# A change to a kernel

A Trainium2 kernel in raw Bass. Each change is traced through the code before it is run; then its result is given, and at the end why.

## The inputs

From the reference program:

~~~python
kernel_name = 'mk_vit_tower_d2_tok_img768_r4_d709d2'
~~~

The reference program's inputs, by name, type and shape:

~~~text
x: float32 [64, 3, 64, 64]
L0_tok_gamma: float32 [3840]
L0_tok_beta: float32 [3840]
L0_tok_W: float32 [3840, 192]
L0_tok_b: float32 [192]
L0_attn_qkv_w: float32 [576, 192]
L0_attn_qkv_b: float32 [576]
L0_attn_out_w: float32 [192, 192]
L0_attn_out_b: float32 [192]
L0_ffn_router_w: float32 [192, 8]
L0_ffn_router_b: float32 [8]
L0_ffn_w1: float32 [8, 192, 288]
L0_ffn_b1: float32 [8, 288]
L0_ffn_w2: float32 [8, 288, 192]
L0_ffn_b2: float32 [8, 192]
L1_attn_ln1_w: float32 [192]
L1_attn_ln1_b: float32 [192]
L1_attn_ln2_w: float32 [192]
L1_attn_ln2_b: float32 [192]
L1_attn_decay: float32 [192]
L1_attn_first: float32 [192]
L1_attn_Wk_a: float32 [192, 192]
L1_attn_Wv_a: float32 [192, 192]
L1_attn_Wr_a: float32 [192, 192]
L1_attn_Wo_a: float32 [192, 192]
L1_attn_Wk_f: float32 [768, 192]
L1_attn_Wv_f: float32 [192, 768]
L1_attn_Wr_f: float32 [192, 192]
L1_ffn_Wg: float32 [8, 192]
L1_ffn_bg: float32 [8]
L1_ffn_Wqkv: float32 [576, 192]
L1_ffn_bqkv: float32 [576]
L1_ffn_Wproj: float32 [192, 192]
L1_ffn_bproj: float32 [192]
L1_ffn_A: float32 [8, 16, 192]
L1_ffn_ba: float32 [8, 16]
L1_ffn_Bm: float32 [8, 576, 16]
L1_ffn_bb: float32 [8, 576]
~~~

## The kernel

This version passes the check below. Parts that the changes do not touch are left out, as marked.

~~~python
from contextlib import ExitStack
import numpy as np
from concourse import mybir
F32 = mybir.dt.float32
F16 = mybir.dt.float16
ALU = mybir.AluOpType
ACT = mybir.ActivationFunctionType
AX = mybir.AxisListType.X
P = 128
C = 192
CB = C - P
SEQ = 16
NT = 8
TOK = NT * P
HALF = TOK // 2
# ... lines 16 to 19 left out
E = 8
HID = 288
NCH = E * HID // P
# ... lines 23 to 26 left out
WS = 16.0
# ... lines 28 to 30 left out
K_ID = 0
# ... lines 32 to 36 left out
K_N = K_TRI + E * E
C_QB0, C_B1, C_LN1WA, C_LN1WB, C_LN1BA, C_LN1BB, C_LN2WA, C_LN2WB, C_LN2BA, C_LN2BB, C_DECA, C_DECB, \
    C_FIRA, C_FIRB, C_BA, C_QB1 = 0, 5, 23, 24, 25, 26, 27, 28, 29, 30, 31, 32, 33, 34, 35, 36
C_N = 41
# ... lines 41 to 45 left out
    LATE[_name] = _at
    _at += _width
LATE_N = _at
EARLY = {"qkv0": 0, "out0": 3 * C, "router": 4 * C}
EARLY_N = 4 * C + E
FULL_N = 6 * C + 3 * C + 3 * C
# ... lines 52 to 66 stand in the diff
        self.latest, self.count, self.total = {}, {}, 0
    def add(self, name, bank=None, by=None, at=None, counted=True):
        if bank is None:
            bank = self.total % 8
        self.bank[name] = bank
        self.before[name] = self.latest.get(bank)
        self.latest[bank] = name
        by = by or f"bank_free{bank}"
        self.count[by] = at or self.count.get(by, 0) + 1
        self.release[name] = (by, self.count[by])
        if counted:
            self.total += 1
            self.done[name] = self.total
def plan_fills():
# ... lines 81 to 85 left out
        for pr in pairs:
# ... lines 87 to 100 left out
    def attention(a):
        for step, hf in ATTENTION_ORDER:
# ... lines 103 to 115 left out
            elif step in ("values0", "values1"):
                for g in range(4):
                    f.add(("va", a, hf, int(step[-1]), g), by="v_dve_ready" if g % 2 == 0 else "v_act_ready")
                f.add(("vb", a, hf, int(step[-1])), by="v_act_ready")
            else:
                for i in range(4 if step in ("st", "ot") else 2):
                    f.add((step, a, hf, i), by={"st": "st_ready", "pt": "pt_ready", "ot": "os_ready"}.get(step))
    attention(0)
    for u in range(UNITS + 1):
        if u < UNITS:
            for n, _, _ in unit_chunks(u):
                f.add(("h", n), bank=n % 4, by="gelu_ready")
            if u == 0:
# ... lines 129 to 134 stand in the diff
            if u == 2:
                for hf in range(2):
                    f.add(("ct", hf), bank=4 + hf, by="ct_ready")
# ... lines 138 to 146 stand in the diff
    kvr(("k", 0), ("v", 0))
    norm("mix1", (2, 3))
    kvr(("k", 1))
    for b in range(3):
        for i in range(2):
            f.add(("gap", b, i), by="gap_read")
        if b == 0:
            kvr(("k", 2))
        for i in range(3):
            f.add(("over", b, i), by="ew_ready")
# ... lines 157 to 162 left out
    for pr in range(4):
# ... lines 164 to 169 left out
    for pr in range(2):
# ... lines 171 to 173 left out
    for pr in range(2):
        f.add(("kv", 0, pr))
    for pr in range(2):
        f.add(("r", 1, pr), by="tanh_ready")
    for pr in range(2):
# ... lines 179 to 190 left out
def build(nc, tok_x, tok_w, tok_wh, tok_g, tok_bt, tok_b, early, moe1, moe2, moe_b2, late, full, cols, rows, consts,
          out):
    f = plan_fills()
    with ExitStack() as ctx:
        def sb(name, shape, dt=F32):
            return ctx.enter_context(nc.sbuf_tensor(name, shape, dt))
        def sem(name):
            return ctx.enter_context(nc.semaphore(name))
        H = sb("H", [P, NT, C])
        K = sb("K", [P, K_N])
        col = sb("col", [P, C_N])
# ... lines 202 to 226 left out
        b2s = sb("b2s", [E, C])
        T_WORDS = 6144
        T = sb("T", [P, T_WORDS])
        BW = HALF + 1
        RW = 3 * BW
        R = sb("R", [P, 14 * RW])
        Q = sb("Q", [P, 6144])
        PS = ctx.enter_context(nc.psum_tensor("PS", [P, 8, 512], F32))
        def bank(name):
            return PS[:, f.bank[name], :]
        Z = T[:, 0:NT * C].rearrange("p (t n) -> p t n", t=NT)
# ... lines 238 to 255 left out
        m1a = R[:, 16384:16384 + M1].bitcast(F16).rearrange("p (l n) -> p l n", l=2)
        m1b = R[:, 16384 + M1:16384 + 2 * M1].bitcast(F16).rearrange("p (l n) -> p l n", l=2)
        m2 = sb("m2", [P, 2, NCH * C], F16)
# ... lines 259 to 266 left out
        O_hi = Q[:, 5376:5888].bitcast(F16).rearrange("p (t k n) -> p t k n", t=4, k=2)
        O_lo = Q[:, 5888:6144].bitcast(F16).rearrange("p (t n) -> p t n", t=4)
        smx = sb("smx", [P, 2, 3, 2 * NH])
        ranks = [v.rearrange("p (l t e f) -> p l t e f", l=2, t=NT, e=E) for v in (Q[:, 5120:6144], R[:, 20480:21504])]
        ge = [Q[:, 512 * i:512 * i + 512] for i in range(3)]
# ... lines 272 to 277 stand in the diff
        sy_bl = Q[:, 1280:1536].bitcast(F16)
        sy_hi = (sy_ah[:, 0:HALF], sy_bh, sy_ah[:, HALF:TOK])
        sy_lo = (sy_al[:, 0:HALF], sy_bl, sy_al[:, HALF:TOK])
        kfr = [Q[:, 1536 + 512 * i:2048 + 512 * i] for i in range(2)]
        kfs = [R[:, 512 * i:512 + 512 * i] for i in range(2)]
        kfh = Q[:, 3072:4608].bitcast(F16).rearrange("p (m n) -> p m n", m=6)
        kfl = Q[:, 4608:6144].bitcast(F16).rearrange("p (m n) -> p m n", m=6)
        kfh = (kfh, R[:, 8192:9728].bitcast(F16).rearrange("p (m n) -> p m n", m=6))
        kfl = (kfl, R[:, 9728:11264].bitcast(F16).rearrange("p (m n) -> p m n", m=6))
        tr_ = R[:, 2048:2048 + 4 * 2 * C].rearrange("p (r n) -> p r n", r=4)
# ... lines 288 to 301 left out
        loaded = {n: sem("in_" + n) for n in ("consts", "cols", "tokg", "early", "moe", "late", "full", "b2")}
# ... lines 303 to 307 left out
        psum_filled = sem("psum_filled")
        bank_free = [sem(f"bank_free{i}") for i in range(8)]
# ... lines 310 to 326 left out
        wlo = sem("wlo")
# ... lines 328 to 335 left out
        p_ready = sem("p_ready")
        pt_ready = sem("pt_ready")
        os_ready = sem("os_ready")
        ot_ready = sem("ot_ready")
        gate_ready = sem("gate_ready")
# ... lines 341 to 346 stand in the diff
        prod_ready = sem("prod_ready")
        re_ready = sem("re_ready")
        M_ready = sem("M_ready")
        ev_ready = sem("ev_ready")
        ew_ready = sem("ew_ready")
# ... lines 352 to 357 left out
        sq_ready = sem("sq_ready")
        kf_ready = sem("kf_ready")
        tanh_ready = sem("tanh_ready")
        ce_ready = sem("ce_ready")
        hw_ready = sem("hw_ready")
# ... lines 363 to 369 stand in the diff
        moe_pieces = []
        for a in range(0, M1, 576):
            moe_pieces.append((raw_m1a[:, a:a + 576], m1a[:, 0, a:a + 576], m1a[:, 1, a:a + 576], WS))
        for a in range(0, M1, 576):
            moe_pieces.append((raw_m1b[:, a:a + 576], m1b[:, 0, a:a + 576], m1b[:, 1, a:a + 576], WS))
# ... lines 375 to 383 stand in the diff
            late_pieces.append((raw_lb[:, a:b], late_b[:, 0, a:b], late_b[:, 1, a:b], WS))
        FW = 6 * C
        for a, b, s in ((0, 576, WS), (576, FW, WS), (FW, FW + 576, 1.0), (FW + 576, FULL_N, WS)):
            late_pieces.append((raw_f[:, a:b], fullp[:, 0, a:b], fullp[:, 1, a:b], s))
        NM, NL, N1 = len(moe_pieces), len(late_pieces), 2 * M1 // 576
        @block.sync
        def _(sp):
            sp.dma_start(K[:], consts).then_inc(loaded["consts"], 16)
            sp.dma_start(gbt[:, 0:32], tok_g).then_inc(loaded["tokg"], 16)
            sp.dma_start(gbt[:, 32:64], tok_bt).then_inc(loaded["tokg"], 16)
            sp.dma_start(tok_in[0], tok_x[0]).then_inc(x_in[0], 16)
            for k in (3, 0, 4, 1):
                sp.dma_start(raw_w[:, k], tok_w[:, k]).then_inc(tokw_in[k], 16)
            sp.dma_start(tok_in[1], tok_x[1]).then_inc(x_in[1], 16)
            for k in (5, 2):
                sp.dma_start(raw_w[:, k], tok_w[:, k]).then_inc(tokw_in[k], 16)
            sp.dma_start(raw_wh, tok_wh).then_inc(tokw_in[6], 16)
            sp.dma_start(tokb[:], tok_b).then_inc(loaded["cols"], 16)
            sp.dma_start(col[:], cols).then_inc(loaded["cols"], 16)
            sp.dma_start(rowr[:], rows).then_inc(loaded["cols"], 16)
            sp.dma_start(tok_in[2], tok_x[2]).then_inc(x_in[2], 16)
            sp.dma_start(raw_early, early).then_inc(loaded["early"], 16)
            sp.dma_start(b2s[:], moe_b2).then_inc(loaded["b2"], 16)
            for t in range(3, NT):
                sp.wait_ge(tokn_ready, t - 2)
                sp.dma_start(tok_in[t % 3], tok_x[t]).then_inc(x_in[t % 3], 16)
            sp.wait_ge(tokw_ready, 1)
            sp.wait_ge(act_step, 2)
            sp.wait_ge(folded, 3)
            sp.wait_ge(bank_free[f.bank["beta"]], f.release["beta"][1])
# ... lines 414 to 422 stand in the diff
                sp.dma_start(out[:, 2 * pr:2 * pr + 2, :], H[:, 2 * pr:2 * pr + 2, :]).then_inc(out_done, 16)
            sp.wait_ge(out_done, 4 * 16)
        @block.gpsimd
        def _(pool):
            nc.gpsimd.memset(mhalf[:], -0.5)
# ... lines 428 to 432 left out
            def one_over_std(n, t, w=1):
                pool.wait_ge(var_ready, n + 1)
                nc.gpsimd.tensor_scalar(ve[:, t:t + w], mv[:, t:t + w, 1], EPS, None, ALU.add).then_inc(pool_step, 1)
                steps[0] += 1
                pool.wait_ge(pool_step, steps[0])
                nc.gpsimd.tensor_tensor(rstd[:, t:t + w], ve[:, t:t + w], mhalf[:, 0:w], ALU.pow).then_inc(rstd_ready, 1)
            def low_part(n, raw, hi, lo):
                pool.wait_ge(whi, n + 1)
                nc.gpsimd.tensor_tensor(lo, raw, hi, ALU.subtract).then_inc(wlo, 1)
# ... lines 442 to 470 left out
            for t in range(4, NT):
                one_over_std(n, t)
                n += 1
            for i, (raw, hi, lo, _) in enumerate(moe_pieces):
                if i == 11:
                    for t in (0, 2):
                        one_over_std(n, t, 2)
                        n += 1
                low_part(i, raw, hi, lo)
            for t in (4, 6):
                one_over_std(n, t, 2)
# ... lines 482 to 496 stand in the diff
                                        ALU.mult).then_inc(ev_ready, 1)
            def denominator(b):
                pool.wait_ge(ew_ready, 3 * b + 3)
                pool.wait_ge(state_ready, b + 1)
                ef, eb = start(Mf, b), start(Mb, b, 1)
# ... lines 502 to 515 left out
        def _(act):
            hn = [0]
            def filled(name):
                act.wait_ge(psum_filled, f.done[name])
            def x_high(phase, pairs_=range(4)):
                for pr in pairs_:
                    name = ("x", phase, pr)
                    filled(name)
                    nc.scalar.activation(X_hi[:, 2 * pr:2 * pr + 2],
                                         bank(name).rearrange("p (t k n) -> p t k n", t=2, k=2),
                                         ACT.Copy).then_inc(hi_ready, 1)
                    hn[0] += 1
            def tok_norm(t):
                act.wait_ge(nbias_ready, t + 1)
                x, n, s_, b = tok_in[t % 3], tx_n[t % 2], rstd[:, t:t + 1], nbias[:, t % 2:t % 2 + 1]
                nc.scalar.activation(n[:, 0:FEAT], x, ACT.Identity, scale=s_, bias=b).then_inc(tokn_ready, 1)
            act.wait_ge(loaded["tokg"], 32)
# ... lines 533 to 542 left out
            nc.scalar.activation(wf[:, 6], raw_wh[:, 0], ACT.Copy, scale=gbt[:, 30:31]).then_inc(act_step, 1)
            nc.scalar.activation(wf[:, 7], raw_wh[:, 1], ACT.Copy, scale=gbt[:, 31:32]).then_inc(act_step, 1)
            tok_norm(1)
            for t in range(NT):
                for i in range(2):
# ... lines 548 to 551 left out
                    nc.scalar.activation(tx_f[t % 2][:, 4 * i:4 * i + 4, :], bank(name), ACT.Copy).then_inc(
# ... lines 553 to 555 left out
                if t == 0:
                    act.wait_ge(loaded["cols"], 48)
                    nc.scalar.activation(col16[:], col[:], ACT.Copy, scale=WS).then_inc(cols_ready, 1)
                    act.wait_ge(loaded["consts"], 16)
                    nc.scalar.activation(id16[:], K[:, K_ID:K_ID + P], ACT.Copy).then_inc(cols_ready, 1)
                    act.wait_ge(const_ready, 1)
                    for a, b, s_ in ((R_OUT, C, WS * WS), (R_RT, E, WS), (R_PJ, C, WS * WS), (R_GT, E, WS)):
                        nc.scalar.activation(row2[0:1, a:a + b], rowr[:, a:a + b], ACT.Copy,
                                             scale=s_).then_inc(cols_ready, 1)
                if t in (1, 2):
                    act.wait_ge(loaded["early"], 16)
                    w = (early_a, early_b)[t - 1]
                    nc.scalar.activation(w[:, 0, :], raw_early[:, t - 1], ACT.Copy, scale=WS).then_inc(wearly, 1)
                if t in (4, 6):
                    x_high("attn0", (t // 2 - 2,))
            def high_part(raw, hi, lo, scale):
                nc.scalar.activation(hi, raw, ACT.Copy, scale=scale).then_inc(act_step, 1)
                ast[0] += 1
                nc.scalar.activation(raw, raw, ACT.Copy, scale=scale).then_inc(whi, 1)
            ast = [2]
            def x_high_affine(phase, pairs_):
                for pr in pairs_:
                    act.wait_ge(xf_ready, xf[0] + 1)
                    xf[0] += 1
                    nc.scalar.activation(X_hi[:, 2 * pr:2 * pr + 2], xt_f[phase][:, pr], ACT.Copy).then_inc(hi_ready, 1)
                    hn[0] += 1
            xf = [0]
            def attention(a, before, spare=lambda step: None):
                cb = C_QB0 if a == 0 else C_QB1
                def values(hf, hl):
                    for g in (1, 3):
                        name = ("va", a, hf, hl, g)
                        filled(name)
                        nc.scalar.activation(VA[:, hl, 8 * g:8 * g + 8, :],
                                             bank(name).bitcast(F16).rearrange("p (s n) -> p s n", s=8),
                                             ACT.Copy).then_inc(v_act_ready, 1)
                    name = ("vb", a, hf, hl)
                    filled(name)
                    nc.scalar.activation(VB[:, hl], bank(name).bitcast(F16).rearrange("p (s n) -> p s n", s=16),
                                         ACT.Copy).then_inc(v_act_ready, 1)
                for step, hf in ATTENTION_ORDER:
                    if (step, hf) in before:
                        before[step, hf]()
                    if step == "qkv":
# ... lines 600 to 602 left out
                        for i, (s, o, m) in enumerate(SLOTS):
                            name = ("qkv", a, hf, s)
                            filled(name)
                            nc.scalar.activation(pairs[s][0:m, 0, :], bank(name)[0:m], ACT.Identity,
                                                 bias=col16[0:m, cb + i:cb + i + 1]).then_inc(hi_ready, 1)
# ... lines 608 to 614 left out
                    elif step == "pt":
                        for pr in range(2):
                            name = (step, a, hf, pr)
                            filled(name)
                            nc.scalar.activation(PT[:, 0, pr], bank(name)[:, 0:3 * P].rearrange("p (k n) -> p k n", k=3),
                                                 ACT.Copy).then_inc(hi_ready, 1)
                            hn[0] += 1
                    elif step == "ot":
                        for pr in range(2):
                            act.wait_ge(os_ready, 4 * (2 * a + hf) + 2 * pr + 2)
                            ts = slice(2 * pr, 2 * pr + 2)
                            nc.scalar.activation(O_hi[:, ts, 0], OS[:, ts, 0], ACT.Copy).then_inc(act_step, 1)
                            ast[0] += 1
                            nc.scalar.activation(O_hi[0:CB, ts, 1], OS[0:CB, ts, 1], ACT.Copy).then_inc(hi_ready, 1)
# ... lines 629 to 634 left out
            def moe_high(step):
                for _ in range(spare_pieces.get(step, 0)):
                    if mp[0] < NM:
                        if mp[0] in (0, N1):
                            act.wait_ge(loaded["moe"], 16 if mp[0] == 0 else 32)
# ... lines 640 to 642 left out
            lp = [0]
            def late_high():
                if lp[0] < NL:
                    if lp[0] == 0:
                        act.wait_ge(loaded["late"], 16)
                    if lp[0] == 2 * len(late_cuts):
                        act.wait_ge(loaded["full"], 16)
                    high_part(*late_pieces[lp[0]])
                    lp[0] += 1
            for u in range(UNITS):
                for n, c, slot in unit_chunks(u):
                    filled(("h", n))
                    if n >= 3:
                        act.wait_ge(hp_ready, n - 2)
                    b = col[:, C_B1 + c:C_B1 + c + 1]
                    nc.scalar.activation(ge[n % 3], bank(("h", n)), ACT.Gelu, bias=b,
                                         scale=1.0 / WS).then_inc(act_step, 1)
                    ast[0] += 1
                    if u >= 2:
                        filled(("y", u - 2, 1))
                    nc.scalar.activation(hgh[slot], bank(("h", n)), ACT.Gelu, bias=b,
                                         scale=1.0 / WS).then_inc(gelu_ready, 1)
                if u == 0:
                    x_high("moe", (2, 3))
                    act.wait_ge(gmax_ready, 1)
                    nc.scalar.activation(gat[:, 1], gat[:, 1], ACT.Exp).then_inc(exp_ready, 1)
                if u == 3:
                    for hf in range(2):
                        name = ("ct", hf)
# ... lines 672 to 684 stand in the diff
                    dst, fn, sc = {"k": (rK, ACT.Copy, 1 / WS), "v": (rV, ACT.Copy, 1 / WS),
                                   "r": (rT, ACT.Tanh, 0.5 / WS)}[n]
                    filled(name)
                    nc.scalar.activation(start(dst, block), bank(name), fn, scale=sc).then_inc(kvr_ready, 1)
            def decays(b):
                dec = C_DECB if b == 1 else C_DECA
                for i, (e1, e2) in enumerate(((start(E1f, b), start(E2f, b)), (start(E1b, b), start(E2b, b)))):
                    name = ("gap", b, i)
                    filled(name)
                    nc.scalar.activation(e2, bank(name), ACT.Relu, bias=col[:, dec:dec + 1]).then_inc(act_step, 1)
                    ast[0] += 1
                    nc.scalar.activation(e1, bank(name), ACT.Relu, bias=ndec[:, b % 2:b % 2 + 1],
                                         scale=-1.0).then_inc(gap_read, 1)
                    act.wait_ge(act_step, ast[0])
                    nc.scalar.activation(e2, e2, ACT.Exp, scale=-1.0).then_inc(re_ready, 1)
                    act.wait_ge(gap_read, 2 * b + i + 1)
                    nc.scalar.activation(e1, e1, ACT.Exp, scale=-1.0).then_inc(re_ready, 1)
            def weights(b):
                fir = C_FIRB if b == 1 else C_FIRA
                for i, e in enumerate((start(Mf, b), start(Mb, b, 1), start(rK, b))):
# ... lines 705 to 707 left out
                    nc.scalar.activation(e, bank(name), ACT.Exp, bias=u).then_inc(ew_ready, 1)
            def sy_high(b):
                act.wait_ge(sy_ready, 2 * b + 1)
                nc.scalar.activation(sy_hi[b], start(E1b, b), ACT.Copy).then_inc(hi_ready, 1)
# ... lines 712 to 726 left out
            def ffn_high(hf):
                for m in range(6):
# ... lines 729 to 732 left out
                    nc.scalar.activation(kfr[m % 2], bank(("kf", hf, m)), ACT.Relu, scale=1 / WS).then_inc(relu_ready, 1)
# ... lines 734 to 736 left out
            def receptance(hf):
                for pr in range(2):
                    name = ("r", hf, pr)
                    filled(name)
                    nc.scalar.activation(tr_[:, 2 * hf + pr], bank(name)[:, 0:2 * C], ACT.Tanh,
                                         scale=0.5 / WS).then_inc(tanh_ready, 1)
# ... lines 743 to 750 left out
            def gated(hf):
# ... lines 752 to 754 left out
                nc.scalar.activation(ceF[:, sl], bank(name), ACT.Copy).then_inc(ce_ready, 1)
                nc.scalar.activation(cstack[0:E, sl], bank(name)[0:E], ACT.Copy).then_inc(act_step, 1)
                nc.scalar.activation(cstack[64:64 + E, sl], bank(name)[0:E], ACT.Copy).then_inc(hi_ready, 1)
                ast[0] += 1
                act.wait_ge(hw_ready, 2 * hf + 1)
                nc.scalar.activation(hw_hi[:, sl], hwF, ACT.Copy).then_inc(hi_ready, 1)
# ... lines 761 to 767 left out
        def _(dve):
# ... lines 769 to 776 left out
            def filled(name):
                dve.wait_ge(psum_filled, f.done[name])
            def released(name):
                dve.wait_ge(bank_free[f.bank[name]], f.release[name][1])
# ... lines 781 to 785 left out
            dve.wait_ge(loaded["consts"], 16)
# ... lines 787 to 797 left out
            def tok_out(t):
                name = ("tok", t)
                filled(name)
                V.tensor_tensor(H[:, t], bank(name)[:, 0:C], tokb[:], ALU.add).then_inc(bank_free[f.bank[name]], 1)
                dve.wait_ge(bank_free[f.bank[name]], f.release[name][1])
            tok_stats(0)
            dve.wait_ge(loaded["tokg"], 32)
# ... lines 805 to 893 left out
            def attention(a, after_pair):
# ... lines 895 to 956 left out
                def outputs_low(hf):
# ... lines 958 to 963 left out
                    for pr in range(2):
# ... lines 965 to 967 left out
                        V.tensor_tensor(O_hi[64:P, sl, 1], OS[0:CB, sl, 1], O_hi[0:CB, sl, 1],
                                        ALU.subtract).then_inc(ot_ready, 1)
                def project(hf):
                    for pr in range(2):
# ... lines 972 to 974 left out
                        V.scalar_tensor_tensor(H[:, t:t + 2],
                                               bank(name)[:, 0:2 * C].rearrange("p (t n) -> p t n", t=2),
                                               1.0 / (WS * WS), H[:, t:t + 2], ALU.mult,
                                               ALU.add).then_inc(bank_free[f.bank[name]], 1)
# ... lines 979 to 1026 left out
            def gate_logits(name, tiles):
# ... lines 1028 to 1031 left out
                V.tensor_scalar(g[:, 0], lg, 1.0 / WS, None, ALU.mult).then_inc(bank_free[f.bank[name]], 1)
# ... lines 1033 to 1035 left out
                V.tensor_tensor(g[:, 1], g[:, 0], gsum[:, 0, tiles][:, :, None].broadcast_to(small),
                                ALU.subtract).then_inc(gmax_ready, 1)
# ... lines 1038 to 1060 left out
            for t in range(NT):
# ... lines 1062 to 1065 left out
                if t == 0:
                    filled("beta")
                    dve.wait_ge(loaded["cols"], 48)
                    V.tensor_tensor(tokb[:], tokb[:], bank("beta")[:, 0:C], ALU.add).then_inc(bank_free[f.bank["beta"]], 1)
                    released("beta")
                if t == 2:
                    dve.wait_ge(cols_ready, 6)
                    for a, b, s in ((R_OUT, C, WS * WS), (R_RT, E, WS), (R_PJ, C, WS * WS), (R_GT, E, WS)):
                        V.scalar_tensor_tensor(row2[32:33, a:a + b], rowr[:, a:a + b], s, row2[0:1, a:a + b], ALU.mult,
                                               ALU.subtract).then_inc(cols_ready, 1)
                if t in (4, 5):
                    w = (early_a, early_b)[t - 4]
                    dve.wait_ge(wearly, t - 3)
                    V.scalar_tensor_tensor(w[:, 1], raw_early[:, t - 4], WS, w[:, 0], ALU.mult,
                                           ALU.subtract).then_inc(early_low, 1)
# ... lines 1081 to 1083 left out
                if t >= 2:
                    ln_norm(t - 2, H, seen[t - 2], t - 2)
            tok_out(NT - 1)
            seen[NT - 1] = ln_stats(NT - 1, H)
            ln_norm(NT - 2, H, seen[NT - 2], NT - 2)
            x_low("attn0", (2,))
            ln_norm(NT - 1, H, seen[NT - 1], NT - 1)
            xc[0] = NT
            attention(0, lambda pr: None)
            norm_tiles(H, tiles=range(4, 8))
# ... lines 1094 to 1099 stand in the diff
                    x_affine_low("mix1", (0, 1))
                if u < UNITS:
                    for n, _, slot in unit_chunks(u):
                        dve.wait_ge(gelu_ready, n + 1)
                        V.tensor_tensor(hgl[slot], ge[n % 3], hgh[slot], ALU.subtract).then_inc(hp_ready, 1)
                if u == 1:
                    gates(slice(0, NT), False)
                    V.tensor_scalar(gat[:, 5], gat[:, 4], 1.0 / WS, None, ALU.mult).then_inc(gate_ready, 1)
                    dve.wait_ge(gate_ready, 1)
                if u:
                    hf, e = divmod(u - 1, E)
                    for pr in range(2):
                        name = ("y", u - 1, pr)
                        filled(name)
                        if e:
                            released(("y", u - 2, pr))
                        for j in range(2):
                            t = 4 * hf + 2 * pr + j
# ... lines 1118 to 1133 stand in the diff
                    V.tensor_scalar(ndec[:], col[:, C_DECA:C_DECB + 1], -1.0, None, ALU.mult)
                    V.tensor_scalar(negid[:], K[:, K_ID:K_ID + P], -1.0, None, ALU.mult)
                    for b in range(3):
                        w = start(rW0, b)
                        link(V.tensor_scalar(w, w, deca[b], None, ALU.add))
# ... lines 1139 to 1141 left out
                if u == UNITS - 1:
# ... lines 1143 to 1190 left out
            def outputs(b):
                dve.wait_ge(kvr_ready, KVR_ORDER.index(("r", b)) + 1)
                name = ("num", b)
                filled(name)
                V.scalar_tensor_tensor(start(Af, b), start(rT, b), 1.0, bank(name), ALU.add,
                                       ALU.mult).then_inc(bank_free[f.bank[name]], 1)
                released(name)
                name = ("den", b)
                filled(name)
                V.reciprocal(start(E2b, b), bank(name)).then_inc(bank_free[f.bank[name]], 1)
                released(name)
# ... lines 1202 to 1207 stand in the diff
                if t % 2 == 0:
                    name = ("wo", t // 2)
                    filled(name)
                    V.scalar_tensor_tensor(Z[:, t:t + 2], bank(name)[:, 0:2 * C].rearrange("p (t n) -> p t n", t=2),
                                           0.5 / WS, Z[:, t:t + 2], ALU.mult, ALU.add).then_inc(
                                               bank_free[f.bank[name]], 1)
                    released(name)
            norm_tiles(Z, wo_out, range(0, 4))
# ... lines 1216 to 1220 left out
            def ffn_low(hf):
                for m in range(6):
# ... lines 1223 to 1229 left out
                    V.tensor_tensor(kfl[hf][:, m], kfs[m % 2], kfh[hf][:, m], ALU.subtract).then_inc(kf_ready, 1)
            def ffn_out(hf):
                for pr in range(2):
# ... lines 1233 to 1236 left out
                    V.scalar_tensor_tensor(uu[:, pr], tr_[:, 2 * hf + pr], 1.0, bank(name)[:, 0:2 * C], ALU.add,
                                           ALU.mult).then_inc(bank_free[f.bank[name]], 1)
# ... lines 1239 to 1248 left out
            def gates_by_rank(hf):
# ... lines 1250 to 1252 left out
                V.tensor_copy(crep1[:, tiles].rearrange("p t (r e) -> p t r e", e=E),
                              gat[:, 5, tiles][:, :, None, :].broadcast_to([P, 4, 16, E])).then_inc(gate_ready, 1)
            def gated(hf):
# ... lines 1256 to 1258 left out
                V.tensor_tensor(cstack[32:32 + E, sl], bank(name)[0:E], cstack[0:E, sl],
                                ALU.subtract).then_inc(bank_free[f.bank[name]], 1)
# ... lines 1261 to 1268 left out
                V.tensor_tensor(hw_lo[:, sl], hwF, hw_hi[:, sl], ALU.subtract).then_inc(hw_ready, 1)
# ... lines 1270 to 1274 left out
        def _(pe):
            T_ = nc.tensor
            def free(name):
                if f.before[name]:
                    by, count = f.release[f.before[name]]
                    pe.wait_ge(readers[by], count)
            def mm(o, w, x, start, stop):
                return T_.matmul(o, w, x, start=start, stop=stop, skip_group_check=True)
            ident = K[:, K_ID:K_ID + P]
            pe.wait_ge(loaded["consts"], 16)
            pe.wait_ge(loaded["tokg"], 32)
# ... lines 1286 to 1294 left out
            def tok_turn(t):
                pe.wait_ge(tokn_ready, t + 1)
                for i in range(2):
# ... lines 1298 to 1302 left out
                    last.then_inc(psum_filled, 1)
            def tok_product(t):
# ... lines 1305 to 1314 left out
                last.then_inc(psum_filled, 1)
            xc = [0]
            def turn(phase, pairs_=range(4)):
                for pr in pairs_:
# ... lines 1319 to 1329 left out
                    last.then_inc(psum_filled, 1)
            def by_rows(o, wa, wb, col0, m, hf, more=()):
                xa, xb = X_hi[:, 4 * hf:4 * hf + 4, 0], X_hi[:, 4 * hf:4 * hf + 4, 1]
                xl = X_lo[:, 4 * hf:4 * hf + 4]
                s = slice(col0, col0 + m)
                mm(o, wa[:, 0, s], xa, True, False)
                mm(o, wa[:, 0, s], xl, False, False)
                mm(o, wa[:, 1, s], xa, False, False)
                mm(o, wb[:, 0, s], xb, False, False)
                for w, x in more:
                    mm(o, w, x, False, False)
                return mm(o, wb[:, 1, s], xb, False, True)
# ... lines 1342 to 1349 left out
            def attention(a, x_pairs, before):
# ... lines 1351 to 1369 left out
                def scores(hf):
# ... lines 1371 to 1375 left out
                    for pr in range(2):
# ... lines 1377 to 1400 left out
                        last.then_inc(psum_filled, 1)
                def values(hf, hl):
                    pe.wait_ge(bd_ready, 3 * (2 * a + hf) + 3)
                    for g in range(4):
# ... lines 1405 to 1409 left out
                        last.then_inc(psum_filled, 1)
# ... lines 1411 to 1418 left out
                    last.then_inc(psum_filled, 1)
                def turn_scores(hf):
                    for pr in range(2):
# ... lines 1422 to 1426 left out
                        last.then_inc(psum_filled, 1)
                def turn_probabilities(hf):
                    for pr in range(2):
# ... lines 1430 to 1435 left out
                        last.then_inc(psum_filled, 1)
                def outputs(hf):
# ... lines 1438 to 1441 left out
                    for pr in range(2):
# ... lines 1443 to 1455 left out
                        for s in range(8):
# ... lines 1457 to 1461 left out
                            for k, r in ((0, slice(0, CB)), (1, slice(CB, P))):
                                last = mm(ob[k][0:CB, 0, ol], VB[r, 1, i], PT[r, 0, pr, 2, ql], False, True)
                                if s == 7:
                                    last.then_inc(psum_filled, 1)
                def project(hf):
                    c1 = EARLY["out0"] if a == 0 else LATE["proj"]
                    for pr in range(2):
# ... lines 1469 to 1475 left out
                        last.then_inc(psum_filled, 1)
# ... lines 1477 to 1493 left out
            def router(name, tiles, wa, wb, at, bias):
# ... lines 1495 to 1498 left out
                last.then_inc(psum_filled, 1)
            beta((3, 0, 4))
            for t in range(NT + 1):
                if t < NT:
                    tok_turn(t)
                if t == 0:
                    beta((1, 5, 2, 6, 7)).then_inc(psum_filled, 1)
# ... lines 1506 to 1513 left out
            pe.wait_ge(wlo, N1)
            for u in range(UNITS + 1):
                if u < UNITS:
                    for n, c, _ in unit_chunks(u):
                        free(("h", n))
                        by_rows(bank(("h", n)), m1a, m1b, P * c, P, u // E).then_inc(psum_filled, 1)
                if u == 0:
# ... lines 1521 to 1548 stand in the diff
                            name = ("ct", hf)
                            free(name)
                            for i in range(4):
                                last = T_.transpose(bank(name)[0:E, P * i:P * i + P], gat[:, 4, 4 * hf + i], ident)
# ... lines 1553 to 1568 stand in the diff
                    c0 = LATE["kvr"] + C * "kvr".index(n)
                    free(name)
                    if block == 1:
                        for hf in range(2):
                            last = by_rows(bank(name)[64 * hf:64 * hf + 64], late_a, late_b, c0 + P, CB, hf)
                    else:
                        last = by_rows(bank(name), late_a, late_b, c0, P, block // 2)
                    last.then_inc(psum_filled, 1)
# ... lines 1577 to 1581 left out
            def added(name, *terms):
# ... lines 1583 to 1585 left out
                last.then_inc(psum_filled, 1)
# ... lines 1587 to 1599 left out
            kvr(("r", 0), ("r", 1), ("r", 2))
            for b in range(3):
                pe.wait_ge(prod_ready, b + 1)
                pe.wait_ge(num_ready, b + 1)
                added(("num", b), (ident, start(Af, b)), (ident, start(rV, b)), (ident, start(Ab, b, 1)))
# ... lines 1605 to 1610 stand in the diff
                pe.wait_ge(sy_ready, 4 + 2 * (pr // 2))
                for j in range(2):
                    t = 2 * pr + j
                    o = bank(name)[:, C * j:C * j + C]
                    x = slice(P * t, P * t + P)
                    mm(o, sy_ah[:, x], late_a[:, 0, c0], j == 0, False)
                    mm(o, sy_al[:, x], late_a[:, 0, c0], False, False)
                    mm(o, sy_ah[:, x], late_a[:, 1, c0], False, False)
# ... lines 1619 to 1626 left out
                last.then_inc(psum_filled, 1)
            def ffn_keys(hf):
                for m in range(6):
# ... lines 1630 to 1633 left out
                    by_rows(bank(name), late_a, late_b, LATE["kf"] + P * m, P, hf).then_inc(psum_filled, 1)
            def receptance(hf):
                for pr in range(2):
# ... lines 1637 to 1642 left out
                    last.then_inc(psum_filled, 1)
            def ffn_values(hf):
                for pr in range(2):
# ... lines 1646 to 1657 left out
                    last.then_inc(psum_filled, 1)
# ... lines 1659 to 1667 left out
            def gated(hf):
# ... lines 1669 to 1673 left out
                last.then_inc(psum_filled, 1)
                name = ("la", hf)
                free(name)
                by_rows(bank(name), late_a, late_b, LATE["la"], P, hf).then_inc(psum_filled, 1)
# ... lines 1678 to 1714 left out
def kernel(**inputs):
# ... lines 1716 to 1759 left out
    late = two([g["L1_attn_Wk_a"].T, g["L1_attn_Wv_a"].T, g["L1_attn_Wr_a"].T, g["L1_attn_Wo_a"].T, g["L1_attn_Wk_f"].T,
# ... lines 1761 to 1776 left out
    for name, a in (("tok_x", tok_x), ("tok_w", tok_w), ("tok_wh", tok_wh), ("tok_g", tok_g), ("tok_bt", tok_bt),
# ... lines 1778 to 1782 left out
        args.append(nc.dram_tensor(name, a.shape, F32, kind="ExternalInput").ap())
    args.append(nc.dram_tensor("out", (P, NT, C), F32, kind="ExternalOutput").ap())
# ... lines 1785 to 1787 left out
~~~

## The check

Each version is built for the chip and then run in the instruction-level simulator with its race detector on. The run must end, and the outputs must be finite and agree with the reference within bounds. A version can fail by a data race, a semaphore race, a deadlock, NaN or inf, wrong values, a read of memory that it has not written, or a refusal by the build. The simulator fills memory that was never written with NaN and refuses most reads of bytes that still belong to an earlier tile. The race detector takes semaphore waits and drains, with what follows from them, as order. Queue order serves between TensorE's matmuls and transposes, except in the row-tile case below; on another engine it does not order a compute instruction's write after an earlier compute instruction's read, whatever the distance. It also counts as data races, when nothing orders them, two engines on one PSUM bank and 32-partition quadrant, reads included; two matmuls from different row tiles of one tiling mode into one bank and quadrant; and two Pool instructions in which different Q7 cores both read or both write the same 16 partitions, the cores being counted from each operand's start partition. A wait on an engine's compute instruction covers its earlier compute instructions. Most reads of SBUF or PSUM bytes last written under another tensor's name are refused, padding included.

## Change 1, to the kernel above

~~~diff
--- before.py
+++ after.py
@@ -52,15 +52,8 @@
 SLOTS = (("QA", 0, P), ("KA", P, P), ("VA", 2 * P, P), ("KVB", 3 * P, P), ("QB", 4 * P, CB))
 UNITS = 2 * E
 def unit_chunks(u):
-    e = u % E
-    n = 2 * u + u // 4
-    chunks = []
-    if e % 4 == 0:
-        chunks.append((n, 2 * E + e // 4, 4 + u // 4 % 2))
-        n += 1
-    else:
-        n += 1
-    return chunks + [(n + i, 2 * e + i, (2 * u + i) % 4) for i in range(2)]
+    return [(2 * u + i, 2 * (u % E) + i, (2 * u + i) % 4) for i in range(2)]
+LEFT = {4: 0, 7: 1, 10: 2, 13: 3}
 class Fills:
     def __init__(self):
         self.bank, self.before, self.done, self.release = {}, {}, {}, {}
@@ -129,6 +122,9 @@
                 f.add(("x", "moe", 2), bank=4, by="x_ready", at=7)
                 f.add(("x", "moe", 3), bank=5, by="x_ready", at=8)
                 f.add("router0", bank=6)
+            if u in LEFT:
+                f.add(("hl", LEFT[u]), bank=5 + 2 * (u % 2), by="left_gelu")
+                f.add(("g", LEFT[u]), bank=4 + 2 * (u % 2))
         if u:
             for pr in range(2):
                 f.add(("y", u - 1, pr), bank=4 + 2 * ((u - 1) % 2) + pr)
@@ -138,9 +134,9 @@
             if u == UNITS - 1:
                 for pr in range(2):
                     f.add(("x", "mix1", pr), bank=pr, by="xf_ready")
-            if u % E == 0:
+            if u - 2 in LEFT:
                 for pr in range(2):
-                    f.add(("b2", 2 * (u // E - 1) + pr), bank=4 + 2 * (u % 2) + pr)
+                    f.add(("z", LEFT[u - 2], pr), bank=4 + 2 * (u % 2) + pr)
     def kvr(*names):
         for name in names:
             f.add(name, by="kvr_ready")
@@ -272,6 +268,10 @@
         hgh = [Q[:, 1536 + 512 * i:1792 + 512 * i].bitcast(F16) for i in range(6)]
         hgl = [Q[:, 1792 + 512 * i:2048 + 512 * i].bitcast(F16) for i in range(6)]
         ctT = Q[0:E, 4608:5632]
+        sel = T[0:E, 4608:4864].rearrange("p (a n) -> p a n", a=2)
+        glf = [R[:, 512 * i:512 * i + 512] for i in range(2)]
+        glh = [R[:, 1024 + 256 * i:1280 + 256 * i].bitcast(F16) for i in range(2)]
+        gll = [R[:, 1536 + 256 * i:1792 + 256 * i].bitcast(F16) for i in range(2)]
         sy_ah = Q[:, 0:512].bitcast(F16)
         sy_al = Q[:, 512:1024].bitcast(F16)
         sy_bh = Q[:, 1024:1280].bitcast(F16)
@@ -341,6 +341,10 @@
         ct_ready = sem("ct_ready")
         gelu_ready = sem("gelu_ready")
         hp_ready = sem("hp_ready")
+        left_gelu = sem("left_gelu")
+        left_high = sem("left_high")
+        left_low = sem("left_low")
+        sel_ready = sem("sel_ready")
         kvr_ready = sem("kvr_ready")
         mx_ready = sem("mx_ready")
         gap_read = sem("gap_read")
@@ -363,7 +367,7 @@
         h_ready = sem("h_ready")
         readers = {"tokx_ready": tokx_ready, "x_ready": x_ready, "xf_ready": xf_ready, "qkv_ready": qkv_ready,
                    "st_ready": st_ready, "v_dve_ready": v_dve_ready, "v_act_ready": v_act_ready, "pt_ready": pt_ready,
-                   "os_ready": os_ready, "ct_ready": ct_ready, "gelu_ready": gelu_ready,
+                   "os_ready": os_ready, "ct_ready": ct_ready, "gelu_ready": gelu_ready, "left_gelu": left_gelu,
                    "kvr_ready": kvr_ready, "gap_read": gap_read, "ew_ready": ew_ready, "relu_ready": relu_ready, "tanh_ready": tanh_ready, "hw_ready": hw_ready}
         readers.update({f"bank_free{i}": bank_free[i] for i in range(8)})
         block = ctx.enter_context(nc.Block())
@@ -375,9 +379,10 @@
         for a in range(0, NCH * C, 576):
             moe_pieces.append((raw_m2[:, a:a + 576], m2[:, 0, a:a + 576], m2[:, 1, a:a + 576], WS))
         late_pieces = []
-        raw_la = T[:, 0:LATE_N]
-        raw_lb = T[:, LATE_N:2 * LATE_N]
-        raw_f = T[:, 0:FULL_N]
+        RAW = 8208
+        raw_la = R[:, RAW:RAW + LATE_N]
+        raw_lb = R[:, RAW + LATE_N:RAW + 2 * LATE_N]
+        raw_f = R[:, RAW + 2 * LATE_N:RAW + 2 * LATE_N + FULL_N]
         late_cuts = [(a, min(a + 576, LATE_N)) for a in range(0, LATE_N, 576)]
         for a, b in late_cuts:
             late_pieces.append((raw_la[:, a:b], late_a[:, 0, a:b], late_a[:, 1, a:b], WS))
@@ -414,9 +419,8 @@
             sp.dma_start(T[:, 0:2 * M1], moe1).then_inc(loaded["moe"], 16)
             sp.wait_ge(wlo, N1)
             sp.dma_start(raw_m2, moe2).then_inc(loaded["moe"], 16)
-            sp.wait_ge(wlo, NM)
-            sp.dma_start(T[:, 0:2 * LATE_N], late).then_inc(loaded["late"], 16)
-            sp.wait_ge(wlo, NM + 2 * len(late_cuts))
+            sp.wait_ge(psum_filled, f.done["ot", 0, 1, 3])
+            sp.dma_start(R[:, RAW:RAW + 2 * LATE_N], late).then_inc(loaded["late"], 16)
             sp.dma_start(raw_f, full).then_inc(loaded["full"], 16)
             for pr in range(4):
                 sp.wait_ge(h_ready, pr + 1)
@@ -482,15 +486,18 @@
                 n += 1
             for i, (raw, hi, lo, _) in enumerate(late_pieces):
                 low_part(NM + i, raw, hi, lo)
+                if 7 <= i < 11:
+                    t = 2 * (i % 2 == 0)
+                    one_over_std(n, t, 2)
+                    n += 1
             pool.wait_ge(wlo, NM + NL)
             nc.gpsimd.tensor_copy(fullp[64:64 + E, 0, FW + 576:FULL_N],
                                   fullp[64:64 + E, 1, FW + 576:FULL_N]).then_inc(wlo, 1)
             pool.wait_ge(wlo, NM + NL + 1)
-            for hf in range(2):
-                for _ in ("H", "Z"):
-                    for t in (4 * hf, 4 * hf + 2):
-                        one_over_std(n, t, 2)
-                        n += 1
+            for _ in ("H", "Z"):
+                for t in (4, 6):
+                    one_over_std(n, t, 2)
+                    n += 1
             def weighted(b):
                 pool.wait_ge(re_ready, 4 * b + 4)
                 nc.gpsimd.tensor_tensor(EV[:, HALF * b:HALF * b + HALF], start(E2b, b), start(rV, b),
@@ -672,13 +679,24 @@
                         filled(name)
                         nc.scalar.activation(ctT[:, HALF * hf:HALF * (hf + 1)], bank(name)[0:E],
                                              ACT.Copy).then_inc(ct_ready, 1)
+                if u in LEFT:
+                    n = LEFT[u]
+                    filled(("hl", n))
+                    if n >= 2:
+                        act.wait_ge(left_low, n - 1)
+                    c = C_B1 + 2 * E + n % 2
+                    nc.scalar.activation(glf[n % 2], bank(("hl", n)), ACT.Gelu, bias=col[:, c:c + 1],
+                                         scale=1.0 / WS).then_inc(left_gelu, 1)
+                if u - 1 in LEFT:
+                    n = LEFT[u - 1]
+                    act.wait_ge(bank_free[f.bank["g", n]], f.release["g", n][1])
+                    if n >= 2:
+                        filled(("z", n - 2, 1))
+                    nc.scalar.activation(glh[n % 2], glf[n % 2], ACT.Copy).then_inc(left_high, 1)
                 if u > 1:
-                    late_high()
                     late_high()
                 if u == UNITS - 1:
                     x_high_affine("mix1", (0, 1))
-            while lp[0] < NL:
-                late_high()
             def kvr(*names):
                 for name in names:
                     n, block = name
@@ -1094,6 +1112,8 @@
             x_low("moe", (2, 3))
             dve.wait_ge(loaded["b2"], 16)
             link(V.tensor_scalar(b2s[:], b2s[:], WS, None, ALU.mult))
+            V.tensor_copy(sel.rearrange("p a (k r) -> p (a k) r", r=32),
+                          K[0:E, K_ID:K_ID + E][:, :, None].broadcast_to([E, E, 32])).then_inc(sel_ready, 1)
             gate_logits("router0", slice(0, NT))
             for u in range(UNITS + 1):
                 if u == UNITS:
@@ -1118,16 +1138,29 @@
                             ins = V.scalar_tensor_tensor(H[:, t], bank(name)[:, C * j:C * j + C], gat[:, 5, t, e:e + 1],
                                                          H[:, t], ALU.mult, ALU.add)
                         ins.then_inc(bank_free[f.bank[name]], 1)
-                    if e == E - 1:
+                    if u - 2 in LEFT:
+                        n = LEFT[u - 2]
                         for pr in range(2):
-                            name = ("b2", 2 * hf + pr)
+                            name = ("z", n, pr)
                             filled(name)
-                            released(("y", u - 1, pr))
-                            t = 4 * hf + 2 * pr
+                            released(("y", min(u, E * (n // 2 + 1)) - 1, pr))
+                            t = 4 * (n // 2) + 2 * pr
                             V.scalar_tensor_tensor(H[:, t:t + 2],
                                                    bank(name)[:, 0:2 * C].rearrange("p (t n) -> p t n", t=2), 1.0 / WS,
                                                    H[:, t:t + 2], ALU.mult, ALU.add).then_inc(bank_free[f.bank[name]], 1)
                             released(name)
+                if u in LEFT:
+                    n = LEFT[u]
+                    filled(("g", n))
+                    dve.wait_ge(left_gelu, n + 1)
+                    V.tensor_tensor(glf[n % 2], glf[n % 2], bank(("g", n)), ALU.mult).then_inc(
+                        bank_free[f.bank["g", n]], 1)
+                if u - 1 in LEFT:
+                    n = LEFT[u - 1]
+                    dve.wait_ge(left_high, n + 1)
+                    if n >= 2:
+                        filled(("z", n - 2, 1))
+                    V.tensor_tensor(gll[n % 2], glf[n % 2], glh[n % 2], ALU.subtract).then_inc(left_low, 1)
                 if u == E:
                     link(V.tensor_scalar(col[:, C_DECA:C_FIRB + 1], col[:, C_DECA:C_FIRB + 1], 1.0 / SEQ, None, ALU.mult))
                     link(V.memset(rW0[:], 0.0))
@@ -1202,6 +1235,7 @@
                 V.tensor_tensor(start(E1b, b), start(Af, b), start(E2b, b), ALU.mult).then_inc(sy_ready, 1)
                 next_high()
                 V.tensor_tensor(sy_lo[b], start(E1b, b), sy_hi[b], ALU.subtract).then_inc(sy_ready, 1)
+            dve.wait_ge(wlo, NM + NL + 1)
             for step, b in RECURRENCE_ORDER:
                 {"maxima": maxima, "states": states, "sums": sums, "outputs": outputs}[step](b)
             def wo_out(t):
@@ -1521,28 +1555,51 @@
                     turn("moe", (2, 3))
                     pe.wait_ge(x_ready, 8)
                     router("router0", range(NT), early_a, early_b, EARLY["router"], R_RT)
+                if u in LEFT:
+                    n = LEFT[u]
+                    name = ("hl", n)
+                    free(name)
+                    by_rows(bank(name), m1a, m1b, P * (2 * E + n % 2), P, n // 2).then_inc(psum_filled, 1)
+                    name = ("g", n)
+                    free(name)
+                    pe.wait_ge(ct_ready, 2)
+                    pe.wait_ge(sel_ready, 1)
+                    mm(bank(name), sel[:, n % 2], ctT[:, HALF * (n // 2):HALF * (n // 2 + 1)], True,
+                       True).then_inc(psum_filled, 1)
                 if u:
                     v = u - 1
-                    q = v // 4
-                    r = slice(32 * (v % 4), 32 * (v % 4) + 32)
-                    terms = [(r, 4 + q % 2, 2 * E + q % 2)] + [(slice(0, P), s_, c) for n, c, s_ in unit_chunks(v)[-2:]]
-                    pe.wait_ge(hp_ready, unit_chunks(v)[-1][0] + 1)
+                    pe.wait_ge(hp_ready, 2 * v + 2)
                     if v == 0:
                         pe.wait_ge(wlo, NM)
-                    free(("y", v, 0))
-                    free(("y", v, 1))
-                    for part in (terms[0:1], terms[1:3]):
+                    for pr in range(2):
+                        free(("y", v, pr))
+                        for j in range(2):
+                            o = bank(("y", v, pr))[:, C * j:C * j + C]
+                            x = slice(P * (2 * pr + j), P * (2 * pr + j) + P)
+                            for n, c, slot in unit_chunks(v):
+                                w = slice(C * c, C * c + C)
+                                mm(o, hgh[slot][:, x], m2[:, 0, w], j == 0 and n % 2 == 0, False)
+                                mm(o, hgl[slot][:, x], m2[:, 0, w], False, False)
+                                last = mm(o, hgh[slot][:, x], m2[:, 1, w], False, n % 2 == 1)
+                        last.then_inc(psum_filled, 1)
+                    if u - 2 in LEFT:
+                        n = LEFT[u - 2]
+                        pe.wait_ge(left_low, n + 1)
+                        w = slice(C * (2 * E + n % 2), C * (2 * E + n % 2) + C)
                         for pr in range(2):
+                            name = ("z", n, pr)
+                            free(name)
                             for j in range(2):
-                                o = bank(("y", v, pr))[:, C * j:C * j + C]
-                                x = slice(P * (2 * pr + j), P * (2 * pr + j) + P)
-                                for rows_, slot, c in part:
-                                    w = slice(C * c, C * c + C)
-                                    mm(o, hgh[slot][rows_, x], m2[rows_, 0, w], c >= 2 * E and j == 0, False)
-                                    mm(o, hgl[slot][rows_, x], m2[rows_, 0, w], False, False)
-                                    last = mm(o, hgh[slot][rows_, x], m2[rows_, 1, w], False, c == terms[2][2])
-                            if len(part) == 2:
-                                last.then_inc(psum_filled, 1)
+                                t = 2 * pr + j
+                                o = bank(name)[:, C * j:C * j + C]
+                                x = slice(P * t, P * t + P)
+                                mm(o, glh[n % 2][:, x], m2[:, 0, w], j == 0, False)
+                                mm(o, gll[n % 2][:, x], m2[:, 0, w], False, False)
+                                last = mm(o, glh[n % 2][:, x], m2[:, 1, w], False, n % 2 == 0)
+                            for j in range(2 * (n % 2)):
+                                t = 4 * (n // 2) + 2 * pr + j
+                                last = mm(bank(name)[:, C * j:C * j + C], ctT[:, P * t:P * t + P], b2s[:], False, True)
+                            last.then_inc(psum_filled, 1)
                     if u == 2:
                         pe.wait_ge(gate_ready, 1)
                         for hf in range(2):
@@ -1553,16 +1610,7 @@
                             last.then_inc(psum_filled, 1)
                     if u == UNITS - 1:
                         turn("mix1", (0, 1))
-                    if u % E == 0:
-                        pe.wait_ge(ct_ready, 2)
-                        for pr in range(2):
-                            name = ("b2", 2 * (u // E - 1) + pr)
-                            free(name)
-                            for j in range(2):
-                                t = 2 * name[1] + j
-                                last = mm(bank(name)[:, C * j:C * j + C], ctT[:, P * t:P * t + P], b2s[:], True, True)
-                            last.then_inc(psum_filled, 1)
-            pe.wait_ge(wlo, NM + NL + 1)
+            pe.wait_ge(wlo, NM + 2)
             def kvr(*names):
                 for name in names:
                     n, block = name
@@ -1605,6 +1653,7 @@
                 pe.wait_ge(den_ready, b + 1)
                 added(("den", b), (ident, start(Bf, b)), (ident, start(Bb, b, 1)), (ident, start(rK, b)))
             c0 = slice(LATE["wo"], LATE["wo"] + C)
+            pe.wait_ge(wlo, NM + NL + 1)
             for pr in range(4):
                 name = ("wo", pr)
                 free(name)
~~~

### Trace

1. The diff, in order.
 - `unit_chunks` now yields two chunks per unit, and `LEFT = {4: 0, 7: 1, 10: 2, 13: 3}` is new.
 - `plan_fills`: `hl` and `g` are added before `y`. `z`, at `u - 2 in LEFT`, replaces `b2` and comes after the `x mix1` entries.
 - Buffers: `sel` in T[4608:4864]; `glf`, `glh`, `gll` in R[0:2048].
 - Semaphores: `left_gelu`, `left_high`, `left_low`, `sel_ready`; one new entry in `readers`.
 - Raw late weights move from T to R at 8208, and the sync DMA waits change.
 - Pool: four `one_over_std` calls go between late pieces.
 - ScalarE: left gelus and copies, one `late_high` per unit, no tail loop.
 - VectorE: `sel`, `z`, the `g` product, `gll`, and a wait before the recurrence.
 - TensorE: `hl`, `g`, `y` rewritten, `z`; the `wlo` wait before `kvr` becomes NM + 2, and a full wait moves before `wo`.

2. Chunks. u=0 gives n=0,1 and slots 0,1; u=15 gives n=30,31 and slots 2,3. The wait `hp_ready, 2 * v + 2` covers both chunks of unit v. `hgh` on a slot is rewritten two units later, after `filled(("y", u - 2, 1))`. This closes.

3. Banks of the left fills. At u=4, `hl` 0 takes bank 5 and `g` 0 bank 4; `y` 3 takes 6 and 7. The earlier owners of 4 and 5 are `y` 2, released in VectorE's u=3. `y` 4 at u=5 waits for `g` through `bank_free4` and for `hl` through `left_gelu`. At u=6, `z` 0 takes banks 4 and 5 while `y` 5 holds 6 and 7. At u=9, `z` 1 takes 6 and 7, after `y` 7. At u=15, `z` 3 takes 6 and 7, `y` 14 takes 4 and 5. No bank is shared.

4. Left data. ScalarE writes `glf[0]` at u=4. VectorE multiplies it in place after `left_gelu` 1 and `filled(("g", 0))`. ScalarE copies it at u=5 after the release of `g` 0, and VectorE subtracts after `left_high` 1. For n=2, `glf[0]` is rewritten only after `left_low` 1, and `glh`/`gll` only after `filled(("z", 0, 1))`. This ring closes line by line.

5. Values. `sel` repeats identity column 4a+k over 32 rows, so the matmul spreads four experts' gates over the 32-row groups of chunk 2E+a. `ctT` is copied at ScalarE's u=3, and TensorE waits `ct_ready, 2` at u=4. `b2s` is scaled by WS and `z` is divided by WS. The `b2` term appears once per half, for odd n. These agree.

6. Late pieces. ScalarE runs `late_high` for u=2..15, 14 times. NL is twice the number of 576-wide cuts plus 4, so five cuts give 14. The offsets are left out; the widths named in printed lines (`kvr` 576, `wo` 192, `kf` 768, `qkv` 576, `proj` 192, receptance 192, `la` 128, gates 8) sum to 2632, which is five cuts. Pieces 0 and 1 are the a and b parts of columns 0 to 576; taking `kvr` first, as the order of `late` suggests, NM + 2 covers it.

7. R from 8208. 8208 is 5·1539 + 513, the end of block 0 of the sixth slot. With 2632 columns the raw region ends at 8208 + 5264 + 2304 = 15776, below `m1a` at 16384. The R residents from attention and the slot assignments are left out, so whether the wait on `("ot", 0, 1, 3)` covers every reader cannot be settled from the printed lines.

8. Does TensorE fill in the order in which `plan_fills` counts? Counted names get `self.done[name] = self.total`, and `filled(name)` waits `psum_filled` at that number. For u=4 the plan has h, h, hl, g, y, y; the code has the same. For u=6, 9 and 12 the plan has y, y, z, z; the code has the same. At u=2 `ct` follows `y` in both.

9. At u=15 both `u == UNITS - 1` and `u - 2 in LEFT` hold (15 - 2 = 13). The plan lists `x mix1` under `if u == UNITS - 1:` first, then `("z", LEFT[u - 2], pr)`. With N fills after `y` 14, `done` is N+1 and N+2 for `x mix1` 0 and 1, and N+3 and N+4 for `z` 3. TensorE runs the `if u - 2 in LEFT:` block first and then `turn("mix1", (0, 1))`. So the two `z` fills raise `psum_filled` to N+1 and N+2, and the transposes raise it to N+3 and N+4. The old `b2` fills ran at u=8 and 16, never at 15, so the two orders did not meet before.

10. Consequence on VectorE at u=15. After `y` 14 it reaches `filled(name)` for `("z", 3, 0)`, which waits for N+3. That value needs the first `mix1` transpose on TensorE. `turn` transposes normalised tiles that VectorE makes. The Pool calls that serve them (pieces 7 to 10, "H" then "Z") wait on VectorE's `var_ready`. The loop's only printed place for that work is the `if u == UNITS - 1:` block, which follows the `z` code; its body is left out, and so is `turn`'s wait. On that reading TensorE stops at N+2 waiting for VectorE, and VectorE stops at N+3 waiting for TensorE.

11. Could something else raise `psum_filled`? Every printed increment of it is TensorE's, and its queue is held at `turn`. If instead the norms were made in an earlier unit, the transposes would proceed, and `z` would only be read late. The `mix1` reader would then wait for N+1, a `z` fill, and could read bank 0 while TensorE writes it. The Trainium skill's page on PSUM says that the hardware does not arbitrate such a meeting, so that branch would be a race.

12. Pool order. `one_over_std` at pieces 7 to 10 uses t = 0, 2, 0, 2, then 4, 6, 4, 6, the same sequence as the old loop. Piece 10 needs ScalarE's u=12, which does not depend on VectorE's u=15. No earlier stall follows from it.

13. Weighing: the fill order at u=15 disagrees with its counts on every schedule. The most likely form is a circular wait between VectorE at `z` 3 and TensorE at `turn("mix1", ...)`. A race on bank 0 is the alternative if the norms sit earlier, and the R overlap is only a possibility. The forecast is a deadlock.

Verdict before the run: it deadlocks (chance of passing: 4 in 100).

### Result

The version failed with a data race.

~~~text
RaceCondition: Single-core race (core 0)
READ(H) without proper synchronization with prior op WRITE(H) which is DVE instruction #438, but this READ is only synchronized with DVE instructions through #433.
Prior Instruction I-1862 : DVE TensorScalarPtr wait:S[bank_free4]>=14 out=[dt.float32@H_set+768:[[1536, 128], [1, 192]]] in=[dt.float32@PS_set+3072:[[4096, 128], [1, 192]], dt.float32@gat_set+359:[[384, 128], [1, 1]], dt.float32@H_set+768:[[1536, 128], [1, 192]]] op0=AluOpType.mult reverse0=False op1=AluOpType.add reverse1=False apply_transpose=False is_tensor_scalar_addr=False is_scalar_tensor_tensor=True is_tensor_tensor_scan=False negate_second_output=False 
Current Instruction I-1868 : DVE BNStats out=[dt.float32@stats_set:[[60, 128], [1, 6]]] in=[dt.float32@H_set+768:[[1536, 128], [1, 192]]] 
~~~

## Trying a fix

The message sets VectorE's write #438 against a later BNStats on VectorE. Both address H+768, which is tile 4 (4·192). The gate offset 359 = 5·64 + 4·8 + 7 gives e = 7, and PS+3072 is bank 6, so the write is ("y", 15, 0) at u = 16. Its bank_free4 >= 14 waits only for ("y", 14, 0). Formerly the `if e == E - 1:` block ran here too: it waited for y 15 and then for its own b2 writes. Its replacement, `if u - 2 in LEFT:`, last runs at u = 15, so u = 16 leaves the loop with both y 15 accumulations unawaited. Queue order does not serve on VectorE. The repair can wait for both releases, covering tiles 4 to 7, before the statistics. The end of unit UNITS is the printed place. Half 0 ends in z 1, which has its own released(name).

~~~diff
--- before.py
+++ after.py
@@ -1150,4 +1150,7 @@
                                                    H[:, t:t + 2], ALU.mult, ALU.add).then_inc(bank_free[f.bank[name]], 1)
                             released(name)
+                if u == UNITS:
+                    for pr in range(2):
+                        released(("y", u - 1, pr))
                 if u in LEFT:
                     n = LEFT[u]
~~~

The release of ("y", 15, 0) follows tile 5's write and covers tile 4 before it; the other release covers tiles 6 and 7. Both counts come from VectorE instructions already issued, so the waits cannot block. The report names a unit 16 write, which suggests that VectorE passed z 3 despite the count order of step 9. Remaining risks are that order and the late weights in R, whose neighbours are left out. A pass is likely. Chance of passing: 80 in 100.

The patched version passed the check.

The pass confirms that the two waits cure the fault and that step 9's order mismatch does not fail the check; the patched version was not run on a chip. The message named only tile 4, so the `bank_free7` wait was not tested alone. It holds the first statistics back for tiles 6 and 7 as well. The lines that issue the statistics are left out, so that the ones for tiles 4 to 7 stand after the new waits rests on the message and the pass. Nothing of the change is undone.

## Why change 1 failed

The deciding rule comes from the message and the stated check: VectorE queue order does not order a read after an earlier write, so the last H adds need a completion wait before the statistics. Before the change, `released(("y", u - 1, pr))` and `released(name)` in the b2 block supplied it at u=16.

The Trainium skill's VectorE page says that the drain does not make a same-engine read-after-write safe, yet one intervening VectorE op removed the measured staleness. Other `y` 15 adds stand between this pair, so harm on a chip is unclear.

The trace in hindsight. No step listed the waits that left with the b2 block. Step 3 checked banks at u=15 and stopped; nothing followed `y` 15 at u=16 to its H readers. Evaluating `released(("y", min(u, E * (n // 2 + 1)) - 1, pr))` for n=3 gives `y` 14, and no printed VectorE line then waits for `y` 15.

Step 9 recounts correctly: the plan and TensorE disagree at u=15. Step 10 assumed that the mix1 norms for tiles 0 to 3 come after the `z` code. Step 12 itself places their Pool calls at late pieces 7 to 10, which ScalarE issues at u=9 to 12, so those norms are likely made before u=15 and `turn` need not wait for VectorE's u=15.

Step 11's race branch also fails where the mix1 banks are read after the `z` block on VectorE, as the `xf_ready` release suggests: `filled` for `z` 3 waits N+3 and N+4, which cover all four fills. The patched version keeps this order mismatch and passed, so it is not a failure here. Step 13 took the mismatch for the fault and is wrong in its forecast of a deadlock, as in its alternative of a race on bank 0.

To carry over. When a block that ended a loop's accumulation is moved to an earlier trip, list the waits it carried and check that the last trip's writes are still waited for before the first read after it, even on the same VectorE queue.
